# A change to a kernel

A Trainium2 kernel in raw Bass. Each change is traced through the code before it is run; then its result is given, and at the end why.

## The inputs

From the reference program:

~~~python
kernel_name = 'mk_conv_seq_d2_conv_nchw96_r4_8a7427'
~~~

The reference program's inputs, by name, type and shape:

~~~text
x: float32 [32, 24, 56, 56]
L0_conv_conv_w: float32 [24, 1, 7, 7]
L0_conv_conv_b: float32 [24]
L0_conv_ln_g: float32 [24]
L0_conv_ln_b: float32 [24]
L0_conv_w1: float32 [24, 96]
L0_conv_b1: float32 [96]
L0_conv_w2: float32 [96, 24]
L0_conv_b2: float32 [24]
L0_conv_layer_scale: float32 [24, 1, 1]
L1_conv_fc1_w: float32 [24, 24]
L1_conv_fc1_b: float32 [24]
L1_conv_fc1_s: float32 [24]
L1_conv_fc1_t: float32 [24]
L1_conv_ew: float32 [48, 48]
L1_conv_eb: float32 [48]
L1_conv_es: float32 [48]
L1_conv_et: float32 [48]
L1_conv_fc2_w: float32 [24, 48]
L1_conv_fc2_b: float32 [24]
L1_conv_fc2_s: float32 [24]
L1_conv_fc2_t: float32 [24]
~~~

## The kernel

This version passes the check below.

~~~python
import concourse.bass as bass
import concourse.mybir as mybir
from contextlib import ExitStack
B, C, HW = 32, 24, 56
F = 4 * C
O = 2 * C
KS = 7
PAD = KS // 2
WS = 8
NN = WS * WS
NB = 8
IMG = HW * HW
CHAN = C * IMG
G = 4
Q = B // (2 * G)
SR = WS
L = SR * HW
NS = HW // SR
NI = Q * NS
NSTEP = 2 * NI
WX = HW // WS
NBLK = 4
LB = L // NBLK
NU = NI * WX
GR = 64 + O
W2 = HW // 2
NSH = (KS + 1) // 2
NCB = 4
ICH = B // 2
KC = 64 + HW
ZL = 2 * HW - 1
NEG = -16384.0
NY = 3
AHEAD = 4
NX = 3
COLS = {}
_at = 0
for _name, _n in (("center", 128), ("mean4", G), ("norm4", G), ("ident", 128), ("negi", NN), ("row_j", 1),
                  ("keep", 1), ("one", 1), ("side", 2),
                  ("w1", F), ("w2", 32), ("ls_row", 32), ("ln_g", 1), ("ln_b", 1), ("b1", 1), ("b2", 1), ("ls", 1),
                  ("conv_b", C),
                  ("fc1", 128), ("s1", 1), ("b1f", 1), ("t1", 1),
                  ("edge_p", G * O), ("edge_a", O), ("edge_b", O), ("edge_t", O), ("es_row", O),
                  ("fc2", 64), ("s2_row", 64), ("s2", 1), ("b2f", 1), ("t2", 1)):
    COLS[_name] = (_at, _n)
    _at += _n
NCOL = _at
def build(nc, x, zfilt, params, out):
    F32, BF, U16 = mybir.dt.float32, mybir.dt.bfloat16, mybir.dt.uint16
    ALU, ACT = mybir.AluOpType, mybir.ActivationFunctionType
    ctx = ExitStack()
    with ctx:
        def sb(name, shape, dt=F32):
            return ctx.enter_context(nc.sbuf_tensor(name, shape, dt))
        def sem(name):
            return ctx.enter_context(nc.semaphore(name))
        def at_least(eng, s, count):
            if isinstance(count, int) and count <= 0:
                return
            eng.wait_ge(s, count)
        conv_d = nc.dram_tensor("conv_d", (C, 2, HW, B, W2), F32, kind="Internal").ap()
        x1_d = nc.dram_tensor("x1_d", (NI, G, 2 * C, L), F32, kind="Internal").ap()
        idx_d = nc.dram_tensor("idx_d", (2 * WX, 2, NN, 2, 2 * NB), U16, kind="Internal").ap()
        par = sb("par", [128, NCOL])
        def P(name):
            a, n = COLS[name]
            return par[:, a:a + n]
        toep = [sb(f"toep{i}", [KC, NSH, KC]) for i in range(NCB)]
        xrows = sb("xrows", [128, NCB, B, HW + 2 * PAD])
        xrow = [xrows[:, i, :, :] for i in range(NCB)]
        flat = xrows[:, :, :, :].rearrange("p n b w -> p (n b w)")
        NBUF = 4
        NH = 4
        ht = sb("ht", [128, NBUF, L])
        xt = sb("xt", [128, NBUF, L])
        x1o = sb("x1o", [128, NBUF, L])
        sq = sb("sq", [128, L])
        hcs = sb("hcs", [128, NBUF, L])
        ve = sb("ve", [LB, NBLK * G])
        rs = sb("rs", [LB, NBLK * G])
        rse = sb("rse", [LB, 2, NBLK, G, 32])
        cvo = [t[0:KC, 2 * i:2 * i + 2, :].rearrange("p a l -> p (a l)") for t in (x1o, hcs) for i in range(2)]
        hn = sb("hn", [128, 2, L])
        gl = flat[0:F, 0:2 * G * L].rearrange("p (k g l) -> p k g l", k=2, g=G)
        hr = flat[:, 2 * G * L:(2 * G + 2 * NH) * L].rearrange("p (a l) -> p a l", l=L)
        w1g = sb("w1g", [128, F])
        w2s = sb("w2s", [F, 32])
        b1s = sb("b1s", [F, 1])
        b2s = sb("b2s", [128, 1])
        mhalf = sb("mhalf", [128, WX * G])
        c1 = sb("c1", [128, 1])
        wp = sb("wp", [128, G, O])
        wq = sb("wq", [128, O])
        ws = sb("ws", [128, O])
        f2 = sb("f2", [128, 2, 64])
        c2 = sb("c2", [128, 1])
        identb = sb("identb", [128, 128], BF)
        nidentb = sb("nidentb", [128, 128], BF)
        negb = sb("negb", [128, G, NN], BF)
        x1t = ht[:, :, :].rearrange("p (b u) l -> p b u l", b=2)
        x1r = xt[:, :, :].rearrange("p (b u) l -> p b u l", b=2)
        outs = x1o[:, :, :].rearrange("p (b u) l -> p b u l", b=2)
        yb = sb("yb", [128, NY, WX, 2, NN])
        xc = sb("xc", [128, WX, 2, NN])
        xa = sb("xa", [128, 2, WX, 2, 2, NN])
        rnt = sb("rnt", [128, WX, 2, NN])
        xs = sb("xs", [128, 2, WX, 2, NN])
        sq2 = sb("sq2", [128, 2 * L])
        nv = sb("nv", [128, WX * G])
        hsq = sb("hsq", [128, WX * G])
        rn = sb("rn", [128, WX * G])
        rne = sb("rne", [128, WX, G, 32])
        t8 = sb("t8", [128, 2, G, NB])
        idx = sb("idx", [128, NX, G, NB], U16)
        idxb = sb("idxb", [128, NX, NN, G, NB], U16)
        onehot = sb("onehot", [128, 2, NN, G, NB], BF)
        pb = sb("pb", [128, 2, 3, G, O], BF)
        gel = sb("gel", [GR, 2, G, NN, NB])
        top = sb("top", [GR, 2, G, NN])
        og = sb("og", [GR, 2, G, WX, NN])
        bank = ctx.enter_context(nc.psum_tensor("bank", [128, 8, 512], F32))
        par_in, zeroed, mhalf_set = sem("par_in"), sem("zeroed"), sem("mhalf_set")
        ready, lnb_dot, edge_set = sem("ready"), sem("lnb_dot"), sem("edge_set")
        conv_in = [sem(f"conv_in{i}") for i in range(NCB)]
        conv_dup, conv_zeroed, toep_zeroed = sem("conv_dup"), sem("conv_zeroed"), sem("toep_zeroed")
        conv_mm = sem("conv_mm")
        conv_evac_a, conv_evac_v = sem("conv_evac_a"), sem("conv_evac_v")
        conv_out = [sem(f"conv_out{i}") for i in range(NCB)]
        h_in = [sem(f"h_in{i}") for i in range(NH)]
        x_in = [sem(f"x_in{i}") for i in range(2)]
        x1_out = [sem(f"x1_out{i}") for i in range(2)]
        ctr_d, var_d, mm1_d, mm2_d = sem("ctr_d"), sem("var_d"), sem("mm1_d"), sem("mm2_d")
        sq_d, gelu_d, ve_d, pow_d, hn_d, x1_dn = (sem("sq_d"), sem("gelu_d"), sem("ve_d"), sem("pow_d"), sem("hn_d"),
                                                  sem("x1_dn"))
        hcs_d, rse_d, rb_d = sem("hcs_d"), sem("rse_d"), sem("rb_d")
        s = {}
        for name in ("fc1_mm", "y_done", "ysq_done", "norm_mm", "nv_done", "rn_done", "hrn_done", "rne_done", "rn_mm", "rnt_done",
                     "xa_done", "xs_done", "dist_mm", "p_mm", "hi_done", "res1_mm", "mid_done", "res2_mm", "lo_done",
                     "t8_done", "idx_done", "onehot_done", "gat_mm", "self_mm", "selfg_done", "gel_done", "top_done",
                     "og_done", "fc2_mm", "fin_done"):
            s[name] = sem("g_" + name)
        x1t_in = [sem(f"x1t_in{i}") for i in range(2)]
        x1r_in = [sem(f"x1r_in{i}") for i in range(2)]
        final_out = [sem(f"final_out{i}") for i in range(2)]
        idx_out = sem("idx_out")
        idx_in = [sem(f"idx_in{i}") for i in range(NX)]
        CL = ICH * W2
        EARLY = (0, 2)
        EB = (0, 1, 5, 6)
        DB = 2
        MA, MB = 7, 4
        block = ctx.enter_context(nc.Block())
        @block.sync
        def _(sp):
            def load_channel(c, b):
                sp.dma_start(xrow[b][0:HW, :, PAD:PAD + HW], x[:, c, :, :].rearrange("b h w -> h b w")
                             ).then_inc(conv_in[b], 16)
                for pi, po, s0, kx0 in ((0, 0, 0, 0), (1, 1, 0, 0), (1, 0, 0, 1), (0, 1, 1, 1)):
                    src = zfilt[c, kx0:KS, 0:HW]
                    n = (KS - kx0 + 1) // 2
                    band = bass.AP(tensor=src.tensor, offset=src.offset, ap=[[1, HW], [2 * ZL, n], [1, HW]])
                    sp.dma_start(toep[b][64 * pi:64 * pi + HW, s0:s0 + n, 64 * po:64 * po + HW], band
                                 ).then_inc(conv_in[b], 16)
            def store_channel(c, b):
                sp.wait_ge(conv_evac_a, c + 1)
                sp.wait_ge(conv_evac_v, c + 1)
                for p in range(2):
                    sp.dma_start(conv_d[c, p, :, :, :].rearrange("h b v -> h (b v)"), cvo[b][64 * p:64 * p + HW, :]
                                 ).then_inc(conv_out[b], 16)
            for b in range(NCB):
                sp.wait_ge(conv_zeroed, b + 1)
                sp.wait_ge(toep_zeroed, b + 1)
                load_channel(b, b)
                if b == 1:
                    sp.dma_start(par[:, :], params).then_inc(par_in, 16)
            with sp.Fori(0, C // NCB - 1) as j:
                for b in range(NCB):
                    sp.wait_ge(conv_mm, NCB * j + (b + 1))
                    load_channel(NCB * j + (NCB + b), b)
                    store_channel(NCB * j + b, b)
            for b in range(NCB):
                store_channel(C - NCB + b, b)
            for b in range(NCB):
                sp.wait_ge(conv_out[b], 32 * (C // NCB))
            sp.wait_ge(zeroed, 1)
            def load_h(i, b):
                q, st = i // NS, i % NS
                at_least(sp, ctr_d, 2 * (i - (NH - 1)))
                for g in range(G):
                    sp.dma_start(hr[32 * g:32 * g + C, 2 * b:2 * b + 2, :].rearrange("c a l -> c (a l)").rearrange(
                                     "c (p h w) -> c p h w", p=2, w=2 * W2),
                                 conv_d[:, :, bass.ds((NS - 1) * SR - SR * st, SR), bass.ds(8 * q + 2 * g, 2), :].rearrange(
                                     "c p h u v -> c p h (u v)")).then_inc(h_in[b], 16)
            def load_x(i, b):
                q, st = i // NS, i % NS
                at_least(sp, x1_dn, 2 * (i - 1))
                for g in range(G):
                    sp.dma_start(xt[32 * g:32 * g + C, 2 * b:2 * b + 2, :],
                                 x[bass.ds(8 * q + 2 * g, 2), :, bass.ts(st, SR), :].rearrange("u c h w -> c u (h w)")
                                 ).then_inc(x_in[b], 16)
            def store_x1(i, b):
                sp.wait_ge(x1_dn, 2 * (i + 1))
                for g in range(G):
                    sp.dma_start(x1_d[i, g, :, :].rearrange("(u c) l -> c u l", u=2),
                                 x1o[32 * g:32 * g + C, 2 * b:2 * b + 2, :]).then_inc(x1_out[b], 16)
            for b in range(2):
                load_h(b, b)
            for b in range(2):
                load_x(b, b)
            for b in range(2, NH):
                load_h(b, b)
            with sp.Fori(0, NI // NH - 1) as j:
                for b in range(NH):
                    load_h(NH * j + (b + NH), b)
                    store_x1(NH * j + b, b % 2)
                    load_x(NH * j + (b + 2), b % 2)
            for b in range(2):
                store_x1(NI - 4 + b, b)
                load_x(NI - 2 + b, b)
            def load_iter(i, b):
                at_least(sp, s["fc1_mm"], 2 * (i - 1))
                for g in range(G):
                    sp.dma_start(x1t[32 * g:32 * g + C, b, :, :],
                                 x1_d[i, g, :, :].rearrange("(u c) l -> c u l", u=2)).then_inc(x1t_in[b], 16)
            def load_res(i, b):
                at_least(sp, s["fin_done"], 2 * (i - 1))
                for p in range(2):
                    sp.dma_start(x1r[64 * p:64 * p + 2 * C, b, :, :], x1_d[i, p:G:2, :, :].rearrange("a c l -> c a l")
                                 ).then_inc(x1r_in[b], 16)
            def store_iter(i, b):
                q, st = i // NS, i % NS
                sp.wait_ge(s["fin_done"], 2 * (i + 1))
                for p in range(2):
                    for u in range(2):
                        dst = out[bass.ds(8 * q + (2 * p + u), 2, 4), :, bass.ts(st, SR), :]
                        sp.dma_start(dst.rearrange("a c h w -> c a (h w)"), outs[64 * p + C * u:64 * p + C * u + C, b, :, :]
                                     ).then_inc(final_out[b], 16)
            def pass_idx(m):
                k, r = m % NX, m % (2 * WX)
                sp.wait_ge(s["idx_done"], G * (m + 1))
                for p in range(2):
                    sp.dma_start(idx_d[r, :, :, p, :].rearrange("u i e -> i u e"),
                                 idx[NN * p:NN * p + NN, k, :, :].rearrange("p (u t) e -> p u (t e)", u=2)
                                 ).then_inc(idx_out, 16)
                sp.wait_ge(idx_out, 32 * (m + 1))
                for h in range(2):
                    half = idx_d[r, h, :, :, :]
                    spread = bass.AP(tensor=half.tensor, offset=half.offset, ap=[[0, NN], [1, NN * G * NB]])
                    sp.dma_start(idxb[NN * h:NN * h + NN, k, :, :, :].rearrange("p i s k -> p (i s k)"), spread
                                 ).then_inc(idx_in[k], 16)
            for b in range(2):
                sp.wait_ge(x1_out[b], 16 * G * (NI // 2 - 1))
                load_iter(b, b)
                store_x1(NI - 2 + b, b)
            for b in range(2):
                load_res(b, b)
            for b in range(2):
                sp.wait_ge(x1_out[b], 16 * G * (NI // 2))
            def sp_slot(n):
                i, wx = divmod(n, WX)
                if wx == 0 and i + 3 < NI:
                    load_iter(i + 3, (i + 3) % 2)
                if wx == 3 and i >= 1:
                    store_iter(i - 1, (i - 1) % 2)
                    if i + 1 < NI:
                        load_res(i + 1, (i + 1) % 2)
                if n + AHEAD < NU:
                    pass_idx(n + AHEAD)
            load_iter(2, 0)
            for n in range(AHEAD):
                pass_idx(n)
            for n in range(NU):
                sp_slot(n)
            store_iter(NI - 1, 1)
            for b in range(2):
                sp.wait_ge(final_out[b], 64 * (NI // 2))
        @block.gpsimd
        def _(pool):
            for b in range(NCB):
                nc.gpsimd.memset(xrow[b][:, :, :], 0.0).then_inc(conv_zeroed, 1)
            nc.gpsimd.memset(mhalf[:, :], -0.5).then_inc(mhalf_set, 1)
            nc.gpsimd.memset(rse[:, :, :, :, :], 0.0)
            nc.gpsimd.memset(rne[:, :, :, :], 1.0)
            for t in (ht, xt):
                last = nc.gpsimd.memset(t[:, :, :], 0.0)
            last.then_inc(zeroed, 1)
            pool.wait_ge(mhalf_set, 1)
            def inv_std(m):
                pool.wait_ge(ve_d, m + 1)
                at_least(pool, rse_d, m)
                nc.gpsimd.tensor_tensor(rs[:, :], ve[:, :], mhalf[0:LB, 0:NBLK * G], ALU.pow).then_inc(pow_d, 1)
            inv_std(0)
            with pool.Fori(1, NSTEP) as m:
                inv_std(m)
            def inv_norm(i):
                pool.wait_ge(s["nv_done"], i + 1)
                at_least(pool, s["rne_done"], i)
                nc.gpsimd.tensor_tensor(rn[:, :], nv[:, :], mhalf[:, :], ALU.pow).then_inc(s["rn_done"], 1)
            def scale_y(i, k):
                lo, hi = ((0, 4), (4, WX))[k]
                pool.wait_ge(s["rnt_done"], 2 * i + (k + 1))
                at_least(pool, s["xs_done"], 6 * (i - 1) + 3 * (k + 1))
                y = i % NY
                nc.gpsimd.tensor_tensor(xc[:, lo:hi, :, :].rearrange("p w u i -> p (w u i)"),
                                        rnt[:, lo:hi, :, :].rearrange("p w u i -> p (w u i)"),
                                        yb[:, y, lo:hi, :, :].rearrange("p w u i -> p (w u i)"), ALU.mult
                                        ).then_inc(s["xa_done"], 1)
            for i in range(NI):
                inv_norm(i)
                for k in range(2):
                    scale_y(i, k)
        @block.scalar
        def _(act):
            act.wait_ge(par_in, 16)
            def conv_leave(j, b):
                act.wait_ge(conv_mm, NCB * j + (b + 1))
                at_least(act, conv_out[b], 32 * j)
                nc.scalar.activation(cvo[b][:, 0:CL], bank[0:KC, 2 * b, 0:CL], ACT.Identity,
                                     bias=P("conv_b")[0:KC, bass.ds(NCB * j + b, 1)], scale=1.0
                                     ).then_inc(conv_evac_a, 1)
            for b in range(NCB):
                conv_leave(0, b)
            with act.Fori(1, C // NCB) as j:
                for b in range(NCB):
                    conv_leave(j, b)
            def square(m, r):
                act.wait_ge(ctr_d, m + 1)
                nc.scalar.activation(sq[:, :], bank[:, 0, 0:L], ACT.Square).then_inc(sq_d, 1)
                at_least(act, hn_d, m - NBUF + 1)
                nc.scalar.copy(hcs[:, r % NBUF, :], bank[:, 0, 0:L]).then_inc(hcs_d, 1)
            def gelu(m, r):
                at_least(act, mm2_d, m - 1)
                for g in range(G):
                    act.wait_ge(mm1_d, G * m + (g + 1))
                    nc.scalar.activation(gl[:, r % 2, g, :], bank[0:F, 3 + g, 0:L], ACT.Gelu, bias=b1s[:, 0:1],
                                         scale=1.0).then_inc(gelu_d, 1)
            act.wait_ge(ready, 1)
            act.wait_ge(zeroed, 1)
            for m in range(3):
                square(m, m)
            for m in range(NBUF):
                square(m + 3, m + 3)
                gelu(m, m)
            with act.Fori(1, NSTEP // NBUF - 1) as j:
                for r in range(NBUF):
                    square(NBUF * j + (r + 3), r + 3)
                    gelu(NBUF * j + r, r)
            def make_y(i, u, where):
                act.wait_ge(s["fc1_mm"], 2 * i + (u + 1))
                nc.scalar.activation(yb[:, i % NY, :, u, :], bank[:, where, 0:L].rearrange("p (w i) -> p w i", w=WX),
                                     ACT.Identity, bias=c1[:, 0:1],
                                     scale=P("s1")).then_inc(s["y_done"], 1)
            def square_y(i):
                act.wait_ge(s["y_done"], 2 * (i + 1))
                nc.scalar.activation(sq2[:, :], yb[:, i % NY, :, :, :].rearrange("p w u i -> p (w u i)"), ACT.Square
                                     ).then_inc(s["ysq_done"], 1)
            def take_norm(i, k, where):
                lo, hi = ((0, 4), (4, WX))[k]
                act.wait_ge(s["rn_mm"], 2 * i + (k + 1))
                nc.scalar.copy(rnt[:, lo:hi, :, :].rearrange("p w u i -> p (w u i)"),
                               bank[:, where, 0:(hi - lo) * 2 * NN]).then_inc(s["rnt_done"], 1)
            def stationary(i, k):
                lo, hi = ((0, 4), (4, WX))[k]
                act.wait_ge(s["xa_done"], 2 * i + (k + 1))
                nc.scalar.activation(xs[:, i % 2, lo:hi, :, :].rearrange("p w u i -> p (w u i)"),
                                     xc[:, lo:hi, :, :].rearrange("p w u i -> p (w u i)"), ACT.Identity,
                                     bias=P("one"), scale=P("keep")).then_inc(s["xs_done"], 1)
            def one_side(i, k, t):
                lo, hi = ((0, 4), (4, WX))[k]
                act.wait_ge(s["xa_done"], 2 * i + (k + 1))
                nc.scalar.activation(xa[:, i % 2, lo:hi, :, t, :].rearrange("p w u i -> p (w u) i"),
                                     xc[:, lo:hi, :, :].rearrange("p w u i -> p (w u) i"), ACT.Copy,
                                     scale=P("side")[:, t:t + 1]).then_inc(s["xs_done"], 1)
            def self_gelu(i, x):
                act.wait_ge(s["self_mm"], G * i + (x + 1))
                nc.scalar.activation(og[:, i % 2, x, :, :].rearrange("p w i -> p (w i)"),
                                     bank[0:GR, (MA, MB)[x % 2], 0:L], ACT.Gelu).then_inc(s["selfg_done"], 1)
            def split(n, k, part, waits, done):
                act.wait_ge(waits, n + 1)
                nc.scalar.copy(pb[:, k, part, :, :].rearrange("p g o -> p (g o)"), bank[:, 3, 0:G * O]
                               ).then_inc(done, 1)
            def edge_gelu(n, k, t):
                act.wait_ge(s["gat_mm"], G * n + (t + 1))
                if t == 0:
                    at_least(act, s["top_done"], n - 1)
                nc.scalar.activation(gel[:, k, t, :, :].rearrange("p i k -> p (i k)"), bank[0:GR, EB[t], :], ACT.Gelu
                                     ).then_inc(s["gel_done"], 1)
            def act_slot(n):
                i, wx = divmod(n, WX)
                k = n % 2
                gather, ahead1 = n >= 0, -1 <= n < NU - 1
                if ahead1:
                    split(n + 1, 1 - k, 0, s["p_mm"], s["hi_done"])
                if gather:
                    edge_gelu(n, k, 0)
                    edge_gelu(n, k, 1)
                if ahead1:
                    split(n + 1, 1 - k, 1, s["res1_mm"], s["mid_done"])
                if gather:
                    edge_gelu(n, k, 2)
                    edge_gelu(n, k, 3)
                if ahead1:
                    split(n + 1, 1 - k, 2, s["res2_mm"], s["lo_done"])
                if wx == 0 and i + 1 < NI:
                    take_norm(i + 1, 0, MA)
                if wx == 0 and i + 2 < NI:
                    make_y(i + 2, 0, MB)
                if wx == 1 and i + 1 < NI:
                    take_norm(i + 1, 1, MA)
                    stationary(i + 1, 0)
                if wx == 2 and i + 1 < NI:
                    one_side(i + 1, 0, 0)
                    one_side(i + 1, 0, 1)
                if wx == 3 and i >= 0 and i + 2 < NI:
                    make_y(i + 2, 1, MA)
                if wx == 3 and i + 1 < NI:
                    stationary(i + 1, 1)
                if wx == 4 and i + 2 < NI:
                    square_y(i + 2)
                if wx == 4 and i + 1 < NI:
                    self_gelu(i + 1, 0)
                if wx == 5 and i + 1 < NI:
                    self_gelu(i + 1, 1)
                    one_side(i + 1, 1, 0)
                    one_side(i + 1, 1, 1)
                if wx == 6 and i + 1 < NI:
                    self_gelu(i + 1, 2)
                    self_gelu(i + 1, 3)
            for m in range(NSTEP - NBUF, NSTEP):
                if m + 3 < NSTEP:
                    square(m + 3, m + 3)
                gelu(m, m)
                if m == NSTEP - 3:
                    for u in range(2):
                        make_y(0, u, EARLY[u])
                    square_y(0)
            for k in range(2):
                take_norm(0, k, EARLY[k])
            stationary(0, 0)
            one_side(0, 0, 0)
            one_side(0, 0, 1)
            make_y(1, 0, MB)
            make_y(1, 1, MA)
            for n in range(-AHEAD, NU):
                act_slot(n)
        @block.vector
        def _(dve):
            for b in range(NCB):
                nc.vector.memset(toep[b][:, :, :], 0.0).then_inc(toep_zeroed, 1)
            nc.vector.memset(bank[:, 0:7, L:512], 0.0)
            def duplicate(j, b):
                dve.wait_ge(conv_in[b], 80 * (j + 1))
                nc.vector.tensor_copy(xrow[b][64:64 + HW, :, 0:HW + 2 * PAD - 1], xrow[b][0:HW, :, 1:HW + 2 * PAD]
                                      ).then_inc(conv_dup, 1)
            def conv_leave(j, b):
                dve.wait_ge(conv_mm, NCB * j + (b + 1))
                at_least(dve, conv_out[b], 32 * j)
                nc.vector.tensor_scalar(cvo[b][:, CL:2 * CL], bank[0:KC, 2 * b + 1, 0:CL],
                                        P("conv_b")[0:KC, bass.ds(NCB * j + b, 1)], None, ALU.add
                                        ).then_inc(conv_evac_v, 1)
            for b in range(NCB):
                duplicate(0, b)
            dve.wait_ge(par_in, 16)
            conv_leave(0, 0)
            def conv_round(j):
                for b in range(NCB):
                    duplicate(j, b)
                    if b < NCB - 1:
                        conv_leave(j - 1, b + 1)
                    else:
                        conv_leave(j, 0)
            conv_round(1)
            with dve.Fori(2, C // NCB) as j:
                conv_round(j)
            for b in range(1, NCB):
                conv_leave(C // NCB - 1, b)
            dve.wait_ge(lnb_dot, 1)
            nc.vector.tensor_tensor(b1s[:, :], bank[0:F, 6, 0:1], P("b1")[0:F, :], ALU.add)
            nc.vector.tensor_scalar(w1g[:, :], P("w1"), P("ln_g"), None, ALU.mult)
            nc.vector.tensor_tensor(w2s[:, :], P("w2")[0:F, :], P("ls_row")[0:F, :], ALU.mult)
            nc.vector.tensor_tensor(b2s[:, :], P("b2"), P("ls"), ALU.mult)
            nc.vector.scalar_tensor_tensor(c1[:, :], P("b1f"), P("s1"), P("t1"), ALU.mult, ALU.add)
            esb = P("es_row").unsqueeze(1).broadcast_to([128, G, O])
            nc.vector.tensor_tensor(wp[:, :, :], P("edge_p").rearrange("p (s o) -> p s o", o=O), esb, ALU.mult)
            nc.vector.tensor_tensor(wq[:, :], P("edge_a"), P("edge_b"), ALU.subtract)
            nc.vector.tensor_tensor(ws[:, :], P("edge_a"), P("es_row"), ALU.mult).then_inc(edge_set, 1)
            dve.wait_ge(edge_set, 1)
            nc.vector.tensor_tensor(wq[:, :], wq[:, :], P("es_row"), ALU.mult)
            nc.vector.tensor_tensor(ws[:, :], ws[:, :], P("edge_t"), ALU.add).then_inc(edge_set, 1)
            dve.wait_ge(edge_set, 2)
            nc.vector.tensor_tensor(wq[:, :], wq[:, :], P("edge_t"), ALU.add)
            nc.vector.tensor_tensor(f2[:, 0, :], P("fc2"), P("s2_row"), ALU.mult)
            for k in range(2):
                nc.vector.tensor_tensor(f2[:, 1, C * k:C * (k + 1)], P("fc2")[:, C * (1 - k):C * (2 - k)],
                                        P("s2_row")[:, C * (1 - k):C * (2 - k)], ALU.mult)
            nc.vector.tensor_tensor(f2[:, 1, 2 * C:64], P("fc2")[:, 2 * C:64], P("s2_row")[:, 2 * C:64], ALU.mult)
            nc.vector.scalar_tensor_tensor(c2[:, :], P("b2f"), P("s2"), P("t2"), ALU.mult, ALU.add)
            nc.vector.tensor_copy(identb[:, :], P("ident"))
            nc.vector.tensor_scalar(nidentb[:, :], P("ident"), -1.0, None, ALU.mult)
            nc.vector.tensor_copy(negb[:, :, :], P("negi").unsqueeze(1).broadcast_to([128, G, NN])).then_inc(ready, 1)
            dve.wait_ge(ready, 1)
            dve.wait_ge(zeroed, 1)
            def add_eps(m):
                dve.wait_ge(var_d, m + 1)
                at_least(dve, pow_d, m)
                nc.vector.tensor_scalar(ve[:, :], bank[0:LB, 2, 0:NBLK * G], 1e-5, None, ALU.add).then_inc(ve_d, 1)
            def spread_std(m, r):
                dve.wait_ge(pow_d, m + 1)
                at_least(dve, rb_d, m - 1)
                nc.vector.tensor_copy(rse[:, r % 2, :, :, 0:C].rearrange("p k g c -> p (k g) c"),
                                      rs[:, :].unsqueeze(2).broadcast_to([LB, NBLK * G, C])).then_inc(rse_d, 1)
            def normalise(m, r):
                dve.wait_ge(rb_d, m + 1)
                dve.wait_ge(hcs_d, m + 1)
                at_least(dve, mm1_d, G * (m - 1))
                nc.vector.tensor_tensor(hn[:, r % 2, :], bank[:, 1, 0:L], hcs[:, r % NBUF, :], ALU.mult
                                        ).then_inc(hn_d, 1)
            def residual(m, r, old):
                dve.wait_ge(mm2_d, m + 1)
                dve.wait_ge(x_in[r % NBUF // 2], 16 * G * (old + 1))
                at_least(dve, x1_out[r % NBUF // 2], 16 * G * old)
                nc.vector.scalar_tensor_tensor(x1o[:, r % NBUF, :], bank[:, 7, 0:L], b2s[:, 0:1],
                                               xt[:, r % NBUF, :], ALU.add, ALU.add).then_inc(x1_dn, 1)
            def mlp_slot(m, r, old, first=False):
                end = NSTEP if isinstance(m, int) else 1 << 30
                now = m if isinstance(m, int) else 0
                if now + 1 < end:
                    normalise(m + 1, r + 1)
                if not first:
                    residual(m - 1, (r - 1) % NBUF, old)
                if now + 2 < end:
                    spread_std(m + 2, r)
                if now + 3 < end:
                    add_eps(m + 3)
            add_eps(0)
            spread_std(0, 0)
            add_eps(1)
            spread_std(1, 1)
            normalise(0, 0)
            add_eps(2)
            for m in range(NBUF):
                mlp_slot(m, m, 0, first=m == 0)
            mlp_slot(NBUF, 0, 0)
            with dve.Fori(1, NSTEP // NBUF - 1) as j:
                for r in range(1, NBUF + 1):
                    mlp_slot(NBUF * j + r, r, j)
            def norms(i, bk=MA):
                dve.wait_ge(s["norm_mm"], i + 1)
                at_least(dve, s["rn_done"], i)
                nc.vector.tensor_scalar(nv[:, :], bank[:, bk, 0:WX * G], 1e-24, None, ALU.max)
                nc.vector.tensor_scalar(hsq[:, :], bank[:, bk, 0:WX * G], -0.5, None, ALU.mult).then_inc(s["nv_done"], 1)
            def spread_norm(i):
                dve.wait_ge(s["rn_done"], i + 1)
                at_least(dve, s["rn_mm"], 2 * i)
                nc.vector.tensor_tensor(hsq[:, :], hsq[:, :], rn[:, :], ALU.mult).then_inc(s["hrn_done"], 1)
                nc.vector.tensor_copy(rne[:, :, :, 0:C].rearrange("p w g c -> p (w g) c"),
                                      rn[:, :].unsqueeze(2).broadcast_to([128, WX * G, C]))
                dve.wait_ge(s["hrn_done"], i + 1)
                nc.vector.tensor_tensor(rne[:, :, :, C].rearrange("p w g -> p (w g)"), hsq[:, :], rn[:, :], ALU.mult
                                        ).then_inc(s["rne_done"], 1)
            def dist_of(t):
                return bank[:, DB, NN * t:NN * t + NN]
            def top8(m):
                for t in range(G):
                    nc.vector.max(t8[:, m % 2, t, :], dist_of(t)).then_inc(s["t8_done"], 1)
            def find8(m):
                for t in range(G):
                    nc.vector.max_index(idx[:, m % NX, t, :], t8[:, m % 2, t, :], dist_of(t)).then_inc(s["idx_done"], 1)
            def make_onehot(m):
                dve.wait_ge(idx_in[m % NX], 32 * (m // NX + 1))
                nc.vector.tensor_scalar(onehot[:, m % 2, :, :, :].rearrange("p i s k -> p (i s k)"),
                                        idxb[:, m % NX, :, :, :].rearrange("p i s k -> p (i s k)"), P("row_j"), None,
                                        ALU.is_equal).then_inc(s["onehot_done"], 1)
            def reduce(n, k):
                dve.wait_ge(s["gel_done"], G * (n + 1))
                nc.vector.tensor_reduce(top[:, k, :, :], gel[:, k, :, :, :], axis=mybir.AxisListType.X, op=ALU.max
                                        ).then_inc(s["top_done"], 1)
            def with_self(n, k, i, wx, b):
                dve.wait_ge(s["top_done"], n + 1)
                if wx == 0:
                    dve.wait_ge(s["selfg_done"], G * (i + 1))
                here = og[:, b, :, wx, :]
                nc.vector.tensor_tensor(here, here, top[:, k, :, :], ALU.max).then_inc(s["og_done"], 1)
            def final(i, b, old, a):
                dve.wait_ge(s["fc2_mm"], 2 * (2 * i + (a + 1)))
                if a == 0:
                    dve.wait_ge(x1r_in[b], 32 * (old + 1))
                    at_least(dve, final_out[b], 64 * old)
                nc.vector.scalar_tensor_tensor(outs[:, b, a, :], bank[:, MB, 0:L], c2[:, 0:1], x1r[:, b, a, :],
                                               ALU.add, ALU.add).then_inc(s["fin_done"], 1)
            def dve_slot(n):
                i, wx = divmod(n, WX)
                k = n % 2
                if n >= 1:
                    reduce(n - 1, 1 - k)
                if wx == 5 and i + 2 < NI:
                    norms(i + 2)
                if wx == 2 and i >= 1:
                    final(i - 1, (i - 1) % 2, (i - 1) // 2, 0)
                if wx == 3 and i >= 1:
                    final(i - 1, (i - 1) % 2, (i - 1) // 2, 1)
                if -1 <= n < NU - 1:
                    make_onehot(n + 1)
                if n >= 1:
                    with_self(n - 1, 1 - k, (n - 1) // WX, (n - 1) % WX, (n - 1) // WX % 2)
                if wx == 6 and i + 2 < NI:
                    spread_norm(i + 2)
                if n + AHEAD < NU:
                    dve.wait_ge(s["dist_mm"], n + AHEAD + 1)
                    top8(n + AHEAD)
                    dve.wait_ge(s["t8_done"], G * (n + AHEAD + 1))
                    find8(n + AHEAD)
            for m in range(NSTEP - NBUF + 1, NSTEP):
                mlp_slot(m, m % NBUF, (m - 1) // NBUF)
                if m == NSTEP - 2:
                    norms(0, EARLY[0])
            spread_norm(0)
            residual(NSTEP - 1, NBUF - 1, NSTEP // NBUF - 1)
            for n in range(-AHEAD, 0):
                dve_slot(n)
            for b in range(2):
                dve.wait_ge(x1_out[b], 16 * G * (NI // 2))
            for n in range(NU):
                dve_slot(n)
            reduce(NU - 1, (NU - 1) % 2)
            with_self(NU - 1, (NU - 1) % 2, NI - 1, WX - 1, (NI - 1) % 2)
            for a in range(2):
                final(NI - 1, (NI - 1) % 2, (NI - 1) // 2, a)
        @block.tensor
        def _(pe):
            mm = nc.tensor.matmul
            def conv_channel(j, b):
                pe.wait_ge(conv_dup, NCB * j + (b + 1))
                at_least(pe, conv_evac_a, NCB * j + (b - NCB + 1))
                at_least(pe, conv_evac_v, NCB * j + (b - NCB + 1))
                for sh in range(NSH):
                    for ch in range(2):
                        last = mm(bank[0:KC, 2 * b + ch, 0:CL].rearrange("p (b v) -> p b v", v=W2), toep[b][:, sh, :],
                                  xrow[b][0:KC, ICH * ch:ICH * (ch + 1), 2 * sh:2 * sh + HW - 1:2],
                                  start=sh == 0, stop=sh == NSH - 1)
                last.then_inc(conv_mm, 1)
            for b in range(NCB):
                conv_channel(0, b)
            with pe.Fori(1, C // NCB) as j:
                for b in range(NCB):
                    conv_channel(j, b)
            pe.wait_ge(par_in, 16)
            pe.wait_ge(conv_evac_v, C)
            pe.wait_ge(conv_evac_a, C)
            mm(bank[0:F, 6, 0:1], P("w1")[0:C, :], P("ln_b")[0:C, :], start=True, stop=True).then_inc(lnb_dot, 1)
            pe.wait_ge(ready, 1)
            pe.wait_ge(zeroed, 1)
            def centre(m, r, old):
                b = r // 2 % NH
                pe.wait_ge(h_in[b], 16 * G * (old + 1))
                at_least(pe, hcs_d, m)
                mm(bank[:, 0, 0:L].rearrange("c (h v p) -> c h v p", p=2, v=W2), P("center"),
                   hr[:, 2 * b:2 * b + 2, :].rearrange("c a l -> c (a l)").rearrange(
                       "c (p h u v) -> c u h v p", p=2, u=2, v=W2)[:, r % 2, ::-1, :, :], start=True, stop=True
                   ).then_inc(ctr_d, 1)
            def variance(m):
                pe.wait_ge(sq_d, m + 1)
                at_least(pe, ve_d, m)
                for k in range(NBLK):
                    last = mm(bank[0:LB, 2, G * k:G * k + G], sq[:, LB * k:LB * k + LB], P("mean4"), start=True, stop=True)
                last.then_inc(var_d, 1)
            def turn_std(m, r):
                pe.wait_ge(rse_d, m + 1)
                at_least(pe, hn_d, m)
                for k in range(NBLK):
                    last = mm(bank[:, 1, LB * k:LB * k + LB], rse[:, r % 2, k, :, :].rearrange("p g c -> p (g c)"),
                              P("ident")[0:LB, 0:LB], start=True, stop=True)
                last.then_inc(rb_d, 1)
            def expand(m, r):
                pe.wait_ge(hn_d, m + 1)
                for g in range(G):
                    at_least(pe, gelu_d, G * (m - 1) + (g + 1))
                    mm(bank[0:F, 3 + g, 0:L], w1g[32 * g:32 * g + C, :], hn[32 * g:32 * g + C, r % 2, :], start=True,
                       stop=True).then_inc(mm1_d, 1)
            def contract(m, r):
                at_least(pe, x1_dn, m)
                pe.wait_ge(gelu_d, G * (m + 1))
                for g in range(G):
                    last = mm(bank[32 * g:32 * g + 32, 7, 0:L], w2s[:, :], gl[:, r % 2, g, :], start=True, stop=True)
                last.then_inc(mm2_d, 1)
            def mlp_slot(m, r, j, first=False):
                end = NSTEP if isinstance(m, int) else 1 << 30
                now = m if isinstance(m, int) else 0
                expand(m, r)
                if now + 1 < end:
                    turn_std(m + 1, r + 1)
                if not first:
                    contract(m - 1, r - 1)
                if now + 3 < end:
                    variance(m + 3)
                if now + 4 < end:
                    centre(m + 4, r + 4, j + (r + 4) // (2 * NH))
            for m in range(3):
                centre(m, m, 0)
                variance(m)
            turn_std(0, 0)
            centre(3, 3, 0)
            for m in range(2 * NH):
                mlp_slot(m, m, 0, first=m == 0)
            with pe.Fori(1, NSTEP // (2 * NH) - 1) as j:
                for r in range(2 * NH):
                    mlp_slot(2 * NH * j + r, r, j)
            def fc1(i, u, where):
                if u == 0:
                    pe.wait_ge(x1t_in[i % 2], 64 * (i // 2 + 1))
                    at_least(pe, s["selfg_done"], G * (i - 1))
                else:
                    at_least(pe, s["rnt_done"], 2 * i)
                mm(bank[:, where, 0:L].rearrange("p (w r c) -> p w r c", w=WX, c=WS), P("fc1"),
                   x1t[:, i % 2, u, :].rearrange("p (r w c) -> p w r c", w=WX, c=WS), start=True, stop=True
                   ).then_inc(s["fc1_mm"], 1)
            def norm(i, where):
                pe.wait_ge(s["ysq_done"], i + 1)
                at_least(pe, s["selfg_done"], G * (i - 1) + 1)
                for w in range(WX):
                    last = mm(bank[:, where, G * w:G * w + G], sq2[:, 128 * w:128 * w + 128], P("norm4"), start=True,
                              stop=True)
                last.then_inc(s["norm_mm"], 1)
            def turn_norm(i, k, where):
                if k == 0:
                    pe.wait_ge(s["rne_done"], i + 1)
                    at_least(pe, s["selfg_done"], G * i)
                elif where == MA:
                    pe.wait_ge(s["rnt_done"], 2 * i + 1)
                lo, hi = ((0, 4), (4, WX))[k]
                for w in range(lo, hi):
                    last = mm(bank[:, where, 128 * (w - lo):128 * (w - lo) + 128],
                              rne[:, w, :, :].rearrange("p g c -> p (g c)"), P("ident"), start=True, stop=True)
                last.then_inc(s["rn_mm"], 1)
            def self_terms(i, q):
                if q == 0:
                    pe.wait_ge(s["y_done"], min(2 * (i + 2), 2 * NI))
                    pe.wait_ge(s["rnt_done"], 2 * (i + 1))
                    at_least(pe, s["fin_done"], 2 * (i - 1))
                else:
                    pe.wait_ge(s["nv_done"], min(i + 2, NI))
                    pe.wait_ge(s["selfg_done"], G * i + 2)
                for u in range(2):
                    for x in (2 * q, 2 * q + 1):
                        h = u ^ (x % 2)
                        last = mm(bank[64 * h:64 * h + O, (MA, MB)[x % 2], 0:L], ws[32 * x:32 * x + C + 1, :],
                                  yb[32 * x:32 * x + C + 1, i % NY, :, u, :], start=True, stop=True)
                        if u == 1:
                            last.then_inc(s["self_mm"], 1)
            def fc2(i, a):
                if a == 0:
                    pe.wait_ge(s["og_done"], WX * (i + 1))
                    pe.wait_ge(s["y_done"], min(2 * (i + 3) + 1, 2 * NI))
                    pe.wait_ge(s["selfg_done"], G * min(i + 2, NI))
                else:
                    pe.wait_ge(s["fin_done"], 2 * i + 1)
                for p in range(2):
                    mm(bank[64 * p:64 * p + 64, MB, 0:L], f2[0:GR, p, :],
                       og[:, i % 2, 2 * a + p, :, :].rearrange("p w (r c) -> p r w c", c=WS), start=True, stop=True
                       ).then_inc(s["fc2_mm"], 1)
            def dist(m, i, b, wx):
                if wx == 0:
                    pe.wait_ge(s["xs_done"], 6 * i + 3)
                if wx == 4:
                    pe.wait_ge(s["xs_done"], 6 * i + 6)
                at_least(pe, s["idx_done"], G * m)
                mm(bank[:, DB, 0:G * NN], identb[:, :], negb[:, :, :].rearrange("p t i -> p (t i)"), start=True, stop=False,
                   skip_group_check=True)
                for u in range(2):
                    for p in range(2):
                        last = mm(bank[64 * p:64 * p + NN, DB, 2 * NN * u:2 * NN * u + 2 * NN],
                                  xs[64 * p:64 * p + 64, b, wx, u, :],
                                  xa[64 * p:64 * p + 64, b, wx, u, :, :].rearrange("p t i -> p (t i)"),
                                  start=False, stop=True, skip_group_check=True)
                last.then_inc(s["dist_mm"], 1)
            def project(m, i, b, wx):
                if wx == 0:
                    pe.wait_ge(s["y_done"], 2 * (i + 1))
                at_least(pe, s["lo_done"], m)
                mm(bank[:, 3, 0:G * O], yb[:, b, wx, :, :].rearrange("p u i -> p (u i)"),
                   wp[:, :, :].rearrange("p g o -> p (g o)"), start=True, stop=False, skip_group_check=True
                   ).then_inc(s["p_mm"], 1)
            def subtract(n, k, part, waits, done):
                pe.wait_ge(waits, n + 1)
                mm(bank[:, 3, 0:G * O], nidentb[:, :], pb[:, k, part, :, :].rearrange("p g o -> p (g o)"),
                   start=False, stop=part == 1, skip_group_check=True).then_inc(done, 1)
            def node(n, b, wx):
                at_least(pe, s["gel_done"], G * n)
                for u in range(2):
                    for g in range(G):
                        h = u ^ (g % 2)
                        mm(bank[64 * h:64 * h + O, EB[g], :], wq[32 * g:32 * g + C + 1, :],
                           yb[32 * g:32 * g + C + 1, b, wx, u, :].unsqueeze(2).broadcast_to([C + 1, NN, NB]),
                           start=True, stop=False, skip_group_check=True)
            def gather(n, k, a):
                if a == 0:
                    pe.wait_ge(s["lo_done"], n + 1)
                    pe.wait_ge(s["onehot_done"], n + 1)
                for part in range(3):
                    for g in (2 * a, 2 * a + 1):
                        for u in range(2):
                            h = u ^ (g % 2)
                            last = mm(bank[64 * h:64 * h + O, EB[g], :], pb[64 * u:64 * u + NN, k, part, g, :],
                                      onehot[64 * u:64 * u + NN, k, :, g, :], start=False, stop=part == 2,
                                      skip_group_check=True)
                        if part == 2:
                            last.then_inc(s["gat_mm"], 1)
            def pe_slot(n):
                i, wx = divmod(n, WX)
                k = n % 2
                i1, wx1 = divmod(n + 1, WX)
                i3, wx3 = divmod(n + AHEAD, WX)
                gath, ahead1, aheadx = n >= 0, -1 <= n < NU - 1, n + AHEAD < NU
                if gath:
                    node(n, i % NY, wx)
                if ahead1:
                    project(n + 1, i1, i1 % NY, wx1)
                if gath:
                    gather(n, k, 0)
                if ahead1:
                    subtract(n + 1, 1 - k, 0, s["hi_done"], s["res1_mm"])
                if gath:
                    gather(n, k, 1)
                if wx == 0 and i + 1 < NI:
                    turn_norm(i + 1, 0, MA)
                if wx == 1 and i + 1 < NI:
                    turn_norm(i + 1, 1, MA)
                if wx == 5 and i + 2 < NI:
                    norm(i + 2, MA)
                if aheadx:
                    dist(n + AHEAD, i3, i3 % 2, wx3)
                if ahead1:
                    subtract(n + 1, 1 - k, 1, s["mid_done"], s["res2_mm"])
                if wx == 0 and i + 2 < NI:
                    fc1(i + 2, 0, MB)
                if wx == 1 and i >= 1:
                    fc2(i - 1, 0)
                if wx == 2 and i >= 1:
                    fc2(i - 1, 1)
                if wx == 3 and i >= 0 and i + 2 < NI:
                    fc1(i + 2, 1, MA)
                if wx == 4 and i + 1 < NI:
                    self_terms(i + 1, 0)
                if wx == 6 and i + 1 < NI:
                    self_terms(i + 1, 1)
            for m in range(NSTEP - 2 * NH, NSTEP):
                mlp_slot(m, m % (2 * NH), m // (2 * NH))
                if m == NSTEP - 3:
                    pe.wait_ge(hcs_d, NSTEP)
                    pe.wait_ge(ve_d, NSTEP)
                    for u in range(2):
                        fc1(0, u, EARLY[u])
                if m == NSTEP - 2:
                    norm(0, EARLY[0])
            contract(NSTEP - 1, NSTEP - 1)
            for k in range(2):
                turn_norm(0, k, EARLY[k])
            fc1(1, 0, MB)
            pe.wait_ge(x1_dn, NSTEP)
            fc1(1, 1, MA)
            for n in range(-AHEAD, NU):
                pe_slot(n)
            for a in range(2):
                fc2(NI - 1, a)
def kernel(**inputs):
    import numpy as np
    import concourse.bacc as bacc
    from concourse import mybir as mb
    from concourse.bass_utils import run_bass_kernel_spmd
    a = {k: np.asarray(v) for k, v in inputs.items()}
    par = np.zeros((128, NCOL), np.float32)
    def P(name):
        at, n = COLS[name]
        return par[:, at:at + n]
    for g in range(G):
        r = slice(32 * g, 32 * g + C)
        P("center")[r, r] = np.eye(C) - 1.0 / C
        P("mean4")[r, g] = 1.0 / C
        P("norm4")[r, g] = 1.0
    P("ident")[:] = np.eye(128)
    for u in range(2):
        r = slice(NN * u, NN * u + NN)
        P("negi")[r] = NEG * np.eye(NN)
        P("row_j")[r, 0] = np.arange(NN)
    w1, w2 = a["L0_conv_w1"], a["L0_conv_w2"]
    fc1, ew, fc2 = a["L1_conv_fc1_w"], a["L1_conv_ew"], a["L1_conv_fc2_w"]
    for g in range(G):
        r = slice(32 * g, 32 * g + C)
        P("w1")[r] = w1
        for name, v in (("ln_g", "L0_conv_ln_g"), ("ln_b", "L0_conv_ln_b"), ("b2", "L0_conv_b2"),
                        ("ls", "L0_conv_layer_scale"), ("s1", "L1_conv_fc1_s"), ("b1f", "L1_conv_fc1_b"),
                        ("t1", "L1_conv_fc1_t")):
            P(name)[r, 0] = a[v].reshape(C)
        P("t1")[32 * g + C, 0] = 1.0
        P("fc1")[r, r] = fc1.T
        e = 32 * g + C
        at_g = g * O
        P("edge_p")[r, at_g:at_g + O] = ew[:, C:].T
        P("edge_a")[r], P("edge_b")[r] = ew[:, :C].T, ew[:, C:].T
        P("edge_a")[e], P("edge_t")[e] = a["L1_conv_eb"], a["L1_conv_et"]
        P("keep")[r, 0], P("one")[e, 0] = 1.0, 1.0
        P("side")[32 * g:32 * g + 32, g % 2] = 1.0
    P("w2")[0:F, 0:C] = w2
    P("b1")[0:F, 0] = a["L0_conv_b1"]
    P("ls_row")[:, 0:C] = a["L0_conv_layer_scale"].reshape(1, C)
    P("conv_b")[:] = a["L0_conv_conv_b"].reshape(1, C)
    P("es_row")[:] = a["L1_conv_es"].reshape(1, O)
    for k in range(2):
        r = slice(64 * k, 64 * k + O)
        P("fc2")[r, C * k:C * (k + 1)] = fc2.T
        P("s2_row")[:, C * k:C * (k + 1)] = a["L1_conv_fc2_s"].reshape(1, C)
        for h in range(2):
            r = slice(64 * h + C * k, 64 * h + C * (k + 1))
            for name, v in (("s2", "L1_conv_fc2_s"), ("b2f", "L1_conv_fc2_b"), ("t2", "L1_conv_fc2_t")):
                P(name)[r, 0] = a[v]
    z = np.zeros((C, KS, ZL), np.float32)
    z[:, :, HW - 1 - PAD:HW + PAD] = a["L0_conv_conv_w"].reshape(C, KS, KS).transpose(0, 2, 1)
    nc = bacc.Bacc("TRN2", target_bir_lowering=False, num_devices=1)
    arrays = {"x": np.ascontiguousarray(a["x"]), "zfilt": z, "params": par}
    args = [nc.dram_tensor("in_" + n, v.shape, mb.dt.float32, kind="ExternalInput").ap() for n, v in arrays.items()]
    args.append(nc.dram_tensor("out0", (B, C, HW, HW), mb.dt.float32, kind="ExternalOutput").ap())
    build(nc, *args)
    res = run_bass_kernel_spmd(nc, [{"in_" + n: v for n, v in arrays.items()}], core_ids=[0])
    return res.results[0]["out0"]
~~~

## The check

Each version is built for the chip and then run in the instruction-level simulator with its race detector on. The run must end, and the outputs must be finite and agree with the reference within bounds. A version can fail by a data race, a semaphore race, a deadlock, NaN or inf, wrong values, a read of memory that it has not written, or a refusal by the build. The simulator fills memory that was never written with NaN and refuses most reads of bytes that still belong to an earlier tile.

## Change 1, to the kernel above

~~~diff
--- before.py
+++ after.py
@@ -142,7 +142,7 @@
         x1t_in = [sem(f"x1t_in{i}") for i in range(2)]
         x1r_in = [sem(f"x1r_in{i}") for i in range(2)]
         final_out = [sem(f"final_out{i}") for i in range(2)]
-        idx_out = sem("idx_out")
+        idx_out = [sem(f"idx_out{i}") for i in range(AHEAD)]
         idx_in = [sem(f"idx_in{i}") for i in range(NX)]
         CL = ICH * W2
         EARLY = (0, 2)
@@ -235,19 +235,19 @@
                         dst = out[bass.ds(8 * q + (2 * p + u), 2, 4), :, bass.ts(st, SR), :]
                         sp.dma_start(dst.rearrange("a c h w -> c a (h w)"), outs[64 * p + C * u:64 * p + C * u + C, b, :, :]
                                      ).then_inc(final_out[b], 16)
-            def pass_idx(m):
-                k, r = m % NX, m % (2 * WX)
+            def send_idx(m):
                 sp.wait_ge(s["idx_done"], G * (m + 1))
                 for p in range(2):
-                    sp.dma_start(idx_d[r, :, :, p, :].rearrange("u i e -> i u e"),
-                                 idx[NN * p:NN * p + NN, k, :, :].rearrange("p (u t) e -> p u (t e)", u=2)
-                                 ).then_inc(idx_out, 16)
-                sp.wait_ge(idx_out, 32 * (m + 1))
+                    sp.dma_start(idx_d[m % (2 * WX), :, :, p, :].rearrange("u i e -> i u e"),
+                                 idx[NN * p:NN * p + NN, m % NX, :, :].rearrange("p (u t) e -> p u (t e)", u=2)
+                                 ).then_inc(idx_out[m % AHEAD], 16)
+            def spread_idx(m):
+                sp.wait_ge(idx_out[m % AHEAD], 32 * (m // AHEAD + 1))
                 for h in range(2):
-                    half = idx_d[r, h, :, :, :]
+                    half = idx_d[m % (2 * WX), h, :, :, :]
                     spread = bass.AP(tensor=half.tensor, offset=half.offset, ap=[[0, NN], [1, NN * G * NB]])
-                    sp.dma_start(idxb[NN * h:NN * h + NN, k, :, :, :].rearrange("p i s k -> p (i s k)"), spread
-                                 ).then_inc(idx_in[k], 16)
+                    sp.dma_start(idxb[NN * h:NN * h + NN, m % NX, :, :, :].rearrange("p i s k -> p (i s k)"), spread
+                                 ).then_inc(idx_in[m % NX], 16)
             for b in range(2):
                 sp.wait_ge(x1_out[b], 16 * G * (NI // 2 - 1))
                 load_iter(b, b)
@@ -265,10 +265,14 @@
                     if i + 1 < NI:
                         load_res(i + 1, (i + 1) % 2)
                 if n + AHEAD < NU:
-                    pass_idx(n + AHEAD)
+                    send_idx(n + AHEAD)
+                if n + AHEAD - 1 < NU:
+                    spread_idx(n + AHEAD - 1)
             load_iter(2, 0)
             for n in range(AHEAD):
-                pass_idx(n)
+                send_idx(n)
+                if n >= 1:
+                    spread_idx(n - 1)
             for n in range(NU):
                 sp_slot(n)
             store_iter(NI - 1, 1)
~~~

### Trace

1. The hunks, in order.
   - Hunk 1: `idx_out` goes from one semaphore to four, `idx_out0` to `idx_out3` (AHEAD = 4).
   - Hunk 2: `pass_idx(m)` is split. `send_idx(m)` waits on `idx_done` and issues two DMAs from `idx[.., m % 3]` to `idx_d[m % 14]`, incrementing `idx_out[m % 4]`. `spread_idx(m)` waits for `32 * (m // 4 + 1)` on that semaphore and issues two DMAs from `idx_d[m % 14]` to `idxb[.., m % 3]`, incrementing `idx_in[m % 3]`.
   - Hunk 3: slot n issues `send_idx(n + 4)`, then `spread_idx(n + 3)`. The prologue does send 0, send 1, spread 0, send 2, spread 1, send 3, spread 2.
   Constants: Q = 4, NS = 7, NI = 28, WX = 7, NU = 196.

2. Is every m sent and spread exactly once? The prologue sends 0..3 and spreads 0..2. Slot 0 sends 4 and spreads 3; slot 100 sends 104 and spreads 103. Slot 191 sends 195 and spreads 194. Slot 192 fails `n + AHEAD < NU` (196 < 196) but meets `n + AHEAD - 1 < NU` (195 < 196), so it spreads 195. Slot 193 does neither. Coverage is 0..195 for both, and no call to `pass_idx` remains.

3. Values of `idx_out`. For m = 0 the wait is 32 on semaphore 0, from two DMAs of 16. For m = 4 it is 64 on semaphore 0; for m = 103, semaphore 3 at 32*26 = 832, and uses 3, 7, ..., 103 are 26 sends. For m = 195, semaphore 3 at 32*49 = 1568, after 49 sends. The counts match.

4. Could a wait be met by another send's increments? The Trainium skill, in its DMA page, warns that two in-flight DMAs on one semaphore can fill a count before the earlier has landed. Send m+4 shares a semaphore with send m, but SP order is send(m+1), spread(m), ..., send(m+4), and spread(m) blocks the sequencer until all 32 have arrived. Only sends m and m+1 overlap, on different semaphores. The two halves p = 0, 1 share one, and the wait demands their full sum. A single counter would have been unsafe in this order; the split removes that.

5. DRAM read after write: spread(m) reads what send(m) wrote. Queue order proves nothing, but `sp.wait_ge(idx_out[m % AHEAD], 32 * (m // AHEAD + 1))` precedes both reading DMAs. Send(m+1) may still be writing row (m+1) % 14. Each half is NN*G*NB = 64*4*8 = 2048 elements and one `idx_d[r, h]` is 64*2*16 = 2048, so the read stays in its own row.

6. Is slot `idx[m % 3]` still safe from `find8(m + 3)`? That runs in dve_slot m-1, after `make_onehot(m)` in the same slot, which waits `dve.wait_ge(idx_in[m % NX], 32 * (m // NX + 1))`. Spread(m) increments it only after SP saw send(m) complete. First trip: dve_slot(-1) runs make_onehot(0), then find8(3). For m = 100, slot 99 runs make_onehot(100), then find8(103). The chain idx_out → spread → idx_in → DVE orders the DMA read before the overwrite.

7. Is `idxb[m % 3]` overwritten while make_onehot(m-3) reads it? Spread(m) comes after send(m), whose `sp.wait_ge(s["idx_done"], G * (m + 1))` needs all four increments of find8(m). find8(m) sits in dve_slot(m-4) behind make_onehot(m-3). Does an idx_done increment cover the earlier DVE instruction? The skill describes the Vector queue as strict FIFO, with the next operation not starting until the pipe empties. In addition, spread(m) now follows send(m+1), which waits on find8(m+1) in dve_slot(m-3), one slot later. The guard is thus stronger by a slot, and closes for m = 3 with idx_done 20.

8. Reuse of `idx_d` row m % 14 by send(m+14): it waits on find8(m+14), dve_slot(m+10), far behind make_onehot(m) in dve_slot(m-1), which waited for spread(m) to land. Send(14) against spread(0): find8(14) is in dve_slot 10, make_onehot(0) in dve_slot -1. Ordered.

9. `idx_in[m % 3]`: can spread(m+3) count towards the wait of make_onehot(m)? Spread(m+3) needs idx_done from find8(m+3), which follows make_onehot(m)'s wait on DVE. No overlap exists.

10. Does delaying the spread create a cycle? Spread(m) now stands behind the wait for find8(m+1), dve_slot(m-3), while its consumer is make_onehot(m) in dve_slot(m-1). In dve_slot(m-3), find8(m+1) stands behind make_onehot(m-2), needing spread(m-2), issued behind send(m-1), hence find8(m-1) in dve_slot(m-5). Each dependence goes back at least two slots. Prologue: send(3) needs find8(3), behind make_onehot(0); spread(0) has been issued after send(1), which needs only find8(1) in dve_slot(-3).

11. The other waits now ahead of a spread. At n = 7i+3, `store_iter(i - 1, ...)` waits fin_done 2i and precedes spread(7i+6). That needs final(i-1, a=1) in dve_slot 7i+3, before make_onehot(7i+4), and behind make_onehot(7i+3), whose spread was issued in SP slot 7i. PE's fc2(i-1, 1) in pe_slot 7i+2 follows gather(7i+2), needing make_onehot(7i+2), and dist(7i+6), needing find8(7i+5) in dve_slot 7i+1. All lie earlier. For i = 1, n = 10: the needed spreads are up to 10, and SP issued spread 12 in slot 9. `load_res` waits for the same fin_done value. At n = 7i, `load_iter(i + 3, ..)` waits fc1_mm 2(i+2), from fc1(i+1, 1) in pe_slot 7i-4, or before the slots for i = 0. The last slots: make_onehot(195) in dve_slot 194 uses spread(195) from SP slot 192, before `store_iter(27)`. No cycle there either.

12. Resources and legality. Semaphores: 41 up to `rb_d`, 30 in `s`, 6 for x1t/x1r/final, 4 + 3 for idx, in all 84. DMA shapes, engine and dtypes are unchanged, and no SBUF or DRAM tensor was added. The swapped order alters no PE, ACT or Pool wait.

13. Weighing. The riskiest new access is the spread's read of `idx_d` while the next send is in flight; the per-m wait on `idx_out[m % AHEAD]`, with send(m+4) always issued after it, closes both the data and the semaphore side. The later spread leaves two DVE slots of room. Forecast: the version should pass.

Verdict before the run: it passes the check (chance of passing: 95 in 100).

### Result

The version passed the check. It also gave the right result on a Trainium2 chip.

## Why change 1 passed

A near version failed with a semaphore race:

~~~text
SemaphoreRace: SP (I-790) waits for semaphore $177 idx_out >= 32, which can be met by SP (I-784) (incremented it to 16), SP (I-785) (incremented it to 32) and also by SP (I-787) (incremented it to 48), SP (I-788) (incremented it to 64): on hardware the wait may pass after either.
~~~

From that version to this one:

~~~diff
--- before.py
+++ after.py
@@ -143,5 +143,5 @@
         x1r_in = [sem(f"x1r_in{i}") for i in range(2)]
         final_out = [sem(f"final_out{i}") for i in range(2)]
-        idx_out = sem("idx_out")
+        idx_out = [sem(f"idx_out{i}") for i in range(AHEAD)]
         idx_in = [sem(f"idx_in{i}") for i in range(NX)]
         CL = ICH * W2
@@ -241,7 +241,7 @@
                     sp.dma_start(idx_d[m % (2 * WX), :, :, p, :].rearrange("u i e -> i u e"),
                                  idx[NN * p:NN * p + NN, m % NX, :, :].rearrange("p (u t) e -> p u (t e)", u=2)
-                                 ).then_inc(idx_out, 16)
+                                 ).then_inc(idx_out[m % AHEAD], 16)
             def spread_idx(m):
-                sp.wait_ge(idx_out, 32 * (m + 1))
+                sp.wait_ge(idx_out[m % AHEAD], 32 * (m // AHEAD + 1))
                 for h in range(2):
                     half = idx_d[m % (2 * WX), h, :, :, :]
~~~

The reordering issues `send_idx(m + 1)` before `spread_idx(m)`, so two sends can be in flight when SP waits for the first. Each send posts 16 twice.

In the near version both sends counted on one `idx_out`, and `spread_idx(0)` waited for 32. The message names I-784 and I-785, which take the count to 16 and 32, then I-787 and I-788, which take it to 48 and 64, and the wait I-790. These are evidently send 0, send 1 and spread 0. Increments of send 1 could therefore fill the 32 while part of send 0 had not landed, and spread 0 would read `idx_d` row 0 too early.

This version gives `.then_inc(idx_out[m % AHEAD], 16)` and `sp.wait_ge(idx_out[m % AHEAD], 32 * (m // AHEAD + 1))`. Sends 0 and 1 use different semaphores. Send 4 is the next on semaphore 0, and SP issues it only after the wait of spread 0 has passed.

The rule is the DMA page's: two DMAs in flight must not share a semaphore if a wait concerns only the earlier. The message confirms it. The original kernel kept one semaphore safely, because `sp.wait_ge(idx_out, 32 * (m + 1))` stood inside `pass_idx`, before the next send.

The trace in hindsight. The forecast was right. Step 4 decided it: it names the single counter as unsafe in the new order and shows that only sends m and m+1 overlap. Steps 5, 6 and 10 close the DRAM read, the reuse of `idx` and the possible cycle. The recounts hold: 832 at m = 103, 1568 at m = 195, `idx_done` 20 for spread 3, and 84 semaphores.

Step 7 is false in "the next operation not starting until the pipe empties": the Vector page adds that a next op which is not held starts earlier. Its ordering still has the in-order queue and `dve.wait_ge(s["t8_done"], G * (n + AHEAD + 1))` ahead of `find8`. The result settles the doubt about a cycle for the simulated run, and the chip run gave the right result.

To carry over. When a DMA is moved ahead of the wait for an earlier one on the same semaphore, count which increments can be outstanding at that wait. Give each in-flight transfer group its own semaphore, and check that the increments of the semaphore's next use are ordered after the wait, or after the increments that the wait counts.
